# A change to a kernel

A Trainium2 kernel in raw Bass. Each change is traced through the code before it is run; then its result is given, and at the end why.

## The inputs

From the reference program:

~~~python
kernel_name = 'mk_flamingo_gated_d1_seqx_r8_ee8ec2'
~~~

The reference program's inputs, by name, type and shape:

~~~text
x: float32 [32, 128, 128]
ctx_1024: float32 [32, 128, 128]
g_xattn: float32 [1]
g_ffn: float32 [1]
L0_xattn_Wqkv: float32 [128, 384]
L0_xattn_bqkv: float32 [384]
L0_xattn_Wqkv_aux: float32 [128, 384]
L0_xattn_bqkv_aux: float32 [384]
L0_xattn_Wo: float32 [128, 128]
L0_xattn_bo: float32 [128]
L0_xattn_g: float32 [16]
L0_ffn_gate_w: float32 [64, 128]
L0_ffn_gate_bias: float32 [64]
L0_ffn_We_gate: float32 [64, 128, 64]
L0_ffn_We_up: float32 [64, 128, 64]
L0_ffn_We_down: float32 [64, 64, 128]
L0_ffn_Ws_gate: float32 [128, 64]
L0_ffn_Ws_up: float32 [128, 64]
L0_ffn_Ws_down: float32 [64, 128]
~~~

## The kernel

This version passes the check below. Parts that the changes do not touch are left out, as marked.

~~~python
from contextlib import ExitStack
import concourse.bass as bass
from concourse import mybir
F32 = mybir.dt.float32
F32R = mybir.dt.float32r
BF16 = mybir.dt.bfloat16
FP16 = mybir.dt.float16
ALU = mybir.AluOpType
ACT = mybir.ActivationFunctionType
AXX = mybir.AxisListType.X
P = 128
H, DH = 16, 8
# ... lines 13 to 18 left out
SCORE_ROWS = ((0, ROWS_S), (64, 68 + ROWS_S))
SHIFTED_ROWS = ((0, 64), (64, 68 + ROWS_S))
# ... lines 21 to 25 left out
HPU = 4
UNITS = 2 * H // HPU
ROUNDS = UNITS // 2
E, F = 64, 64
NG, TG, TK = 8, 4, 8
ROUTE_SCALE = 2.5
LOW, MARK, LOWER, HIGH = -3.0e38, -3.2e38, -3.4e38, 3.0e38
class Map:
    def __init__(self, nc, base, end):
        self.nc, self.at, self.end = nc, base, end
    def __call__(self, name, shape, dt):
# ... lines 37 to 39 left out
        t = self.nc.alloc_sbuf_tensor_at(name, shape, dt, offset=self.at)
        self.at += (size + 31) // 32 * 32
        assert self.at <= self.end, (name, self.at, self.end)
        return t
def wait(eng, sem, value):
    if isinstance(value, int) and value <= 0:
        return
    eng.wait_ge(sem, value)
# ... lines 48 to 51 left out
def build(nc, x, ctx, g_xattn, g_ffn, Wqkv, bqkv, Wqkv_aux, bqkv_aux, Wo, bo, g_head,
          gate_w, gate_bias, We_gate, We_up, We_down, Ws_gate, Ws_up, Ws_down, out):
    NB = x.shape[0]
    CH = 2
    TC = CH * P
    base = (nc.sbuf_base + 63) // 64 * 64
    end = nc.sbuf_usable_end
    BODIES = NB // (2 * CH)
    x2d = nc.dram_tensor("x2_scratch", (NB, P, P), F32, kind="Internal").ap()
    q_d = nc.dram_tensor("q_scratch", (NB // CH, PART, P, CH, P), BF16, kind="Internal").ap()
    q0_d = nc.dram_tensor("first_q_scratch", (CH, PART, P, P), BF16, kind="Internal").ap()
    k0_d = nc.dram_tensor("first_k_scratch", (CH, PART, P, 2, P), BF16, kind="Internal").ap()
    k_d = nc.dram_tensor("k_scratch", (NB // CH, PART, P, CH, 2, P), BF16, kind="Internal").ap()
    with ExitStack() as ctx_:
# ... lines 66 to 74 left out
        keep = Map(nc, base, end)
# ... lines 76 to 80 left out
        gw_in = keep("gw_in", [E, P], F32)
        gbias = keep("gbias", [P, E], F32)
        xld = keep("xld", [P, 4, P], F32)
        g_in, xl_in = sem("gate_loaded"), sem("x2_loaded_for_norm")
        NEX = E + 2
        NP = NEX // 2
        W_BYTES = 3 * NP * P * 4
        lo_base = (end - W_BYTES) // 32 * 32
        hi_base = lo_base - W_BYTES
        w_raw = Map(nc, lo_base, end)("weights_raw", [P, 3, NP, P], F32)
        w_lo = Map(nc, lo_base, end)("weights_lo", [P, 3, NP, P], F32R)
        w_hi = Map(nc, hi_base, lo_base)("weights_hi", [P, NP, 3, P], F32R)
        w_in = [sem(f"{n}_weights_loaded") for n in ("expert", "shared", "last_expert")]
        cw_in = [sem(f"cwb_loaded{i}") for i in range(2)]
        cw_one = sem("first_pair_of_cwb_loaded")
        GP = 3
        x2_st = [sem(f"x2_stored{i}") for i in range(2)]
# ... lines 98 to 104 stand in the diff
        cwb = [m_cwb(f"cwb{i}", [P, GP, 4 * P], F32) for i in range(2)]
        v = dict(locals())
        v.update(attention(nc, sem, Map(nc, cw_end, hi_base), Map(nc, cw_base, cw_end), psum, v))
        v.update(experts(nc, sem, psum, v))
# ... lines 109 to 126 left out
def attention(nc, sem, m, m_cw, psum, v):
# ... lines 128 to 134 left out
    NEX, NP, gwT, wts_d, cw_in, cwb, GP = (v[n] for n in ("NEX", "NP", "gwT", "wts_d", "cw_in", "cwb", "GP"))
    xhi, xlo = v["xhi0"], v["xlo0"]
    NB, CH, TC = v["NB"], v["CH"], v["TC"]
    gw_in, gbias, xld, g_in, xl_in = v["gw_in"], v["gbias"], v["xld"], v["g_in"], v["xl_in"]
    NC = NB // CH
    BODY = 2 * CH
    LOOPS = NB // BODY
# ... lines 142 to 144 left out
    HH = H // 2
    x2 = [m(f"x2_{i}", [P, CH, P], F32) for i in range(2)]
    late = NC - 3
    stack_q, stack_k = [], []
    for i in range(NST):
        base = m.at
        stack_q.append(m(f"stack_q{i}", [P, HH, CH, P], BF16))
        stack_k.append(m(f"stack_k{i}", [P, HH, CH, 2, P], BF16))
        if i == late % NST:
            m_late = Map(nc, base, m.at)
# ... lines 155 to 159 left out
    x_at = m.at
    xin = [m(f"xin{i}", [P, CH, P], F32) for i in range(NX)]
    cin_at = m.at
# ... lines 163 to 171 left out
    xcT_at = m.at
# ... lines 173 to 178 left out
    mid_at = m.at
# ... lines 180 to 202 left out
    T = K * P
    EPG = E // NG
    f_xn = m_late("f_xn", [P, K, P], F32)
    f_xT = m_late("f_xT", [P, T], F32)
    f_stats = m("f_stats", [P, K, 6], F32)
    f_mv = m("f_mv", [P, K, 2], F32)
    f_var, f_negm, f_rstd, f_shift, f_mhalf, f_wsum = (m(f"f_{n}", [P, K], F32) for n in (
        "var", "negm", "rstd", "shift", "mhalf", "wsum"))
    f_sig = m_late("f_sig", [P, K, E], F32)
    f_sc_s = m_late("f_sc_s", [P, K * NG, 4], F32)
    f_top_s, f_low_s, f_low_b = (m_late(f"f_{n}", [P, K * NG, 2], F32) for n in ("top_s", "low_s", "low_b"))
    f_tb_s, f_lb_s, f_low_c, f_low_d, f_pen_s = (m_late(f"f_{n}", [P, K * NG, 1], F32) for n in (
        "tb_s", "lb_s", "low_c", "low_d", "pen_s"))
    f_masked = m_late("f_masked", [P, K, E], F32)
    f_gs = m_late("f_gs", [P, K, NG], F32)
    f_gtop = m("f_gtop", [P, K, 2, NG], F32)
    f_grest = m_late("f_grest", [P, K, NG], F32)
# ... lines 220 to 226 stand in the diff
    f_sig_p = s_bank[0][:, 0:K * E]
    f_sc_p = s_bank[0][:, K * E:K * E + 4 * GR].rearrange("p (g e) -> p g e", e=4)
    def spare(first, n):
        return s_bank[1][:, first * GR:(first + n) * GR].rearrange("p (g e) -> p g e", e=n)
# ... lines 231 to 260 left out
    st_mm, p_ok, pv_ok = sem("shifted_scores"), sem("p_ready"), sem("pv_done")
    o_ev, ot_mm, rd_ok, at_ok = sem("o_copied"), sem("o_transposed"), sem("rden_ready"), sem("att_ready")
    at_mm, at_ev, wo_mm = sem("att_transposed"), sem("attT_ready"), sem("wo_done")
    xb_ok, x2_ok = sem("xres_biased"), sem("x2_ready")
    x2_st = v["x2_st"]
    cv_hi, cv_lo = sem("weights_hi_ready"), sem("weights_lo_ready")
    fc_ok, fg_mm, fg_ev = sem("first_consts"), sem("gate_w_transposed"), sem("gate_wT_ready")
# ... lines 268 to 272 left out
    fwt_ev, fwt_st = sem("first_wT_ready"), sem("first_wT_stored")
# ... lines 274 to 281 left out
    EACH_E = 10
    FIRST_E = E // LOOPS
    LAST_E = E - FIRST_E - EACH_E * (LOOPS - 3)
    wts_v = wts_d.rearrange("c (p two) t -> c two p t", two=2)
    x2_four = x2d.rearrange("(c k) t d -> c t k d", k=K)
    SPLIT_FROM, LIGHT = 2, NC - 3
    SPLIT_AT = ([(n, c, 1 + c) for n in range(SPLIT_FROM, LIGHT) for c in range(CH)]
                + [(n, c, r) for n in (LIGHT, LIGHT + 1) for c, r in ((0, 0), (1, 0), (1, 3))]
                + [(NC - 1, c, r) for c, r in ((0, 1), (0, 2), (0, 3), (1, 0), (1, 1))])
# ... lines 291 to 308 left out
    def load_products(eng, to, rows, keys, half, width, done):
# ... lines 310 to 312 left out
        eng.dma_start(to[0:4 * DH], bass.AP(mixed.tensor, mixed.offset,
                                           [[2 * width, 2 * DH], [step * 2 * width, 2], [1, width]])).then_inc(done, 16)
        plain = own[DH:3 * DH] if keys else own[0:2 * DH]
        eng.dma_start(to[4 * DH:6 * DH], plain).then_inc(done, 16)
# ... lines 317 to 333 left out
    def one_rows(i, a):
        to = stack_k[i][:].rearrange("p h c a t -> p (h c) a t")[:, :, a, :].bitcast(F32)
        return to, kones[:, 2 * a:2 * a + 2].bitcast(F32).unsqueeze(1).to_broadcast([P, HH * CH, P // 2])
    def gate_side(eng, a):
        eng.dma_start(gc[:, a:a + 1], v["g_head"].rearrange("(h a b) -> h a b", a=1, b=1).to_broadcast([H, DH, 1])
# ... lines 339 to 342 left out
    def on_sp(sp):
# ... lines 344 to 354 left out
        def load_stack_q(n):
            s = n % NST
            wait(sp, st_mm, UNITS * CH * (n - NST + 1))
# ... lines 358 to 361 left out
        def load_stack_k(n):
            s = n % NST
            wait(sp, st_mm, UNITS * CH * (n - NST + 1))
# ... lines 365 to 377 left out
        def expert_weights(g, j):
            if g in (0, LOOPS - 2):
                e0, ne, done = ((0, FIRST_E, w_in[0]), (E - LAST_E, LAST_E, w_in[2]))[g > 0]
                q0 = e0 // 2
            else:
                e0, ne, done = EACH_E * g + (FIRST_E - EACH_E), EACH_E, w_in[0]
                q0 = EACH_E // 2 * g + (FIRST_E - EACH_E) // 2
            nq = ne // 2
            up = (v["We_gate"], v["We_up"])[j]
            sp.dma_start(w_raw[:, j].rearrange("p q (two f) -> p (q two) f", two=2)[:, e0:e0 + ne, :],
                         up[e0:e0 + ne].rearrange("e d f -> d e f")).then_inc(done, 16)
            down = v["We_down"].rearrange("(p two) f d -> two f p d", two=2)[j]
            sp.dma_start(w_raw[j * F:(j + 1) * F, 2, q0:q0 + nq, :], down[:, q0:q0 + nq, :]).then_inc(done, 16)
        def small_weights(j):
            if j == 0:
                sp.dma_start(gw_in[:], v["gate_w"]).then_inc(g_in, 16)
                sp.dma_start(gbias[:], one(v["gate_bias"]).to_broadcast([P, E])).then_inc(g_in, 16)
            else:
                sp.dma_start(w_raw[:, 0, NP - 1, 0:F], v["Ws_gate"]).then_inc(w_in[1], 16)
                sp.dma_start(w_raw[:, 0, NP - 1, F:P], v["Ws_up"]).then_inc(w_in[1], 16)
                for part in range(2):
                    sp.dma_start(w_raw[part * F:(part + 1) * F, 2, NP - 1, :], v["Ws_down"]).then_inc(w_in[1], 16)
# ... lines 400 to 407 left out
        sp.dma_start(tg_f[:], one(v["g_ffn"]).to_broadcast([P, 1])).then_inc(gate_in, 16)
        sp.dma_start(bo_row[:], one(v["bo"]).to_broadcast([P, P])).then_inc(wo_in, 16)
# ... lines 410 to 425 left out
        def body(g, last):
            for j in range(2):
                n, i = 2 * g + j, j
                if n + 4 < NC:
# ... lines 430 to 448 left out
                if n + 3 < NC:
# ... lines 450 to 460 left out
        sp.wait_ge(fwt_ev, 1)
        sp.dma_start(wts_d[0], f_wT[:]).then_inc(fwt_st, 16)
        sp.wait_ge(fwt_st, 16)
        sp.wait_ge(lo_ok, SPLITS * NC)
        for i in range(2):
            sp.wait_ge(q_st[i], 16 * (NC // 2 - 1 + i))
            sp.wait_ge(k_st[i], 16 * (NC // 2 - 1 + i))
        for gr, q0, q1, done in ((0, 0, 1, cw_one), (0, 1, GP, cw_in[0]), (1, 0, GP, cw_in[1])):
            if gr == 1:
                sp.wait_ge(cw_in[0], 32)
            for half in range(2):
                sp.dma_start(cwb[gr][half * F:(half + 1) * F, q0:q1, :],
                             wts_v[0][half][GP * gr + q0:GP * gr + q1].unsqueeze(0).to_broadcast([F, q1 - q0, T])
                             ).then_inc(done, 16)
        store_x2(NC - 1, 1)
    def on_pool(pool):
# ... lines 477 to 500 left out
        def split(n, half, c):
            e, i = SPLITS * n + half * (c + 1), n % 2
            at = slice(0, TC) if half == 0 else slice(c * TC, (c + 1) * TC)
            src = (full_q[:].rearrange("p c t -> p (c t)"), full_k[:].rearrange("p c a t -> p (c a t)"))[half][:, at]
            hi, mid, low = ((parts_q, parts_k)[half][i][:, (Q_AT, K_AT)[half][s], at] for s in range(PART))
            unit = ones[:, 0:1].to_broadcast([P, TC])
            wait(pool, (q_ev, ka_ev)[half], n + 1)
            if n == 2 and half == 0:
                for done in q_first:
                    wait(pool, done, 16)
# ... lines 511 to 528 left out
        def clear_shift(b):
            n, c = b // CH, b % CH
            wait(pool, st_mm, UNITS * (b + 1))
            none = zero[64:68, 0:1].unsqueeze(1).to_broadcast([4, HH, P // 2])
# ... lines 533 to 535 left out
        def bias_res(n):
            wait(pool, x_in[n % NX], 32 * (n // NX + 1))
            wait(pool, xn_ok, n + 1)
            pool.tensor_tensor(xin[n % NX][:], xin[n % NX][:], bo_row[:].unsqueeze(1).to_broadcast([P, CH, P]),
                               ALU.add).then_inc(xb_ok, 1)
        def clear_v(i):
            pool.memset(V[i][:], 0.0).then_inc(v_zero, 1)
            pool.wait_ge(v_zero, 3 * i + 1)
            pool.memset(V[i][:, 0, :, :, DH], 1.0).then_inc(v_zero, 1)
            pool.memset(V[i][:, 1, :, :, 2 * DH + 1], 1.0).then_inc(v_zero, 1)
        clear_v(0)
# ... lines 547 to 556 stand in the diff
        split(1, 1, 1)
        pool.wait_ge(rstd_ok, 3)
        pool.wait_ge(cstep_v, 4)
        pool.wait_ge(wo_in, 16 * 3)
        for half in range(2):
            pool.tensor_tensor(wo[:, half, :], wo[:, half, :], gc[:, half:half + 1].to_broadcast([P, P]),
                               ALU.mult).then_inc(wo_ok, 1)
        pool.wait_ge(wo_ok, 2)
        for half in range(2):
# ... lines 566 to 571 stand in the diff
            pool.wait_ge(fvar_ok, 2)
            pool.tensor_tensor(f_rstd[:], f_var[:], f_mhalf[:], ALU.pow).then_inc(frs_ok, 1)
            pool.wait_ge(frs_ok, 1)
            pool.tensor_tensor(f_shift[:], f_negm[:], f_rstd[:], ALU.mult).then_inc(frs_ok, 1)
# ... lines 576 to 579 left out
        def weights_done(n):
            return sum(at[0] <= n if n >= LIGHT else at[:2] <= (n, 0) for at in SPLIT_AT)
        def body(g, left):
            for j in range(2):
                n, b = 2 * g + j, BODY * g + CH * j
                if 0 < n and b - 1 + CH * NST < NB:
                    pool.wait_ge(lo_ok, SPLITS * (n + 3))
                    clear_shift(b - 2)
                    clear_shift(b - 1)
# ... lines 589 to 599 stand in the diff
                for q in early:
                    rest_of(q)
                if n + 4 < NC:
                    root_and_shift(n + 4)
                for q in range(weights_done(n - 1) + len(early), weights_done(n)):
                    rest_of(q)
                if n + 3 < NC:
# ... lines 607 to 611 left out
    def on_act(act):
        gate_side(act, 0)
        act.dma_start(tg_x[:], one(v["g_xattn"]).to_broadcast([P, 1])).then_inc(gate_in, 16)
# ... lines 615 to 619 left out
        act.activation(out_by_width(wqk[:, 0, :]), by_width(wqkv[:, 0, :]), ACT.Copy).then_inc(wqk_ok, 1)
        act.activation(out_by_width(wqk[:, 1, :]), by_width(wqkv[:, 1, :]), ACT.Copy).then_inc(wqk_ok, 1)
        act.activation(out_by_width(wqk[:, 2, :]), by_width(wqkva[:, 1, :]), ACT.Copy).then_inc(wqk_ok, 1)
        def clear_stack_q(i):
            return act.activation(stack_q[i][:].rearrange("p h c t -> p (h c t)").bitcast(F32),
                                  zero[:, 0:1].to_broadcast([P, HH * TC // 2]), ACT.Copy)
        def clear_last_stack():
            act.wait_ge(kones_rows, 1)
            clear_stack_q(NST - 1)
            for a in range(2):
                one_col = kones[:, 2 * a:2 * a + 2].bitcast(F32).unsqueeze(1).unsqueeze(1).to_broadcast([P, HH, CH, P // 2])
                ins = act.activation(stack_k[NST - 1][:, :, :, a, :].bitcast(F32), one_col, ACT.Copy)
# ... lines 632 to 637 left out
        def evac_t(n, i):
            wait(act, t_mm, n + 1)
            act.activation(xcT[i][:].rearrange("p a t -> p (a t)"), misc[1][:], ACT.Copy).then_inc(t_ev, 1)
# ... lines 641 to 653 left out
        def copy_v(n, i):
            wait(act, v_mm, n + 1)
            for a in range(2):
                c0 = a * (DH + 1)
                ins = act.activation(V[i][:, a, :, :, c0:c0 + DH],
                                     misc[0][:, a * TC:(a + 1) * TC].rearrange("p (c h d) -> p c h d", h=H, d=DH),
                                     ACT.Copy)
# ... lines 661 to 664 left out
        def exps(b, r):
            pair = ROUNDS * b + r
            wait(act, st_mm, 2 * (pair + 1))
# ... lines 668 to 677 left out
        def copy_o(b, par):
            wait(act, pv_ok, UNITS * (b + 1))
            wait(act, ot_mm, b)
            act.activation(osb[:].rearrange("p u q -> p (u q)"), o_bank[par][:], ACT.Copy).then_inc(o_ev, 1)
        def copy_att(b, par):
            wait(act, at_mm, b + 1)
            wait(act, wo_mm, b)
            act.activation(attT[:].rearrange("p a q -> p (a q)"), o_bank[par][:, 0:2 * P], ACT.Copy).then_inc(at_ev, 1)
        def high_of(q):
            act.activation(pair_hi(q), pair_raw(q), ACT.Copy).then_inc(cv_hi, 1)
        def first_gate():
            act.wait_ge(fg_mm, 1)
            act.activation(gwT[:], misc[0][:, 0:E], ACT.Copy).then_inc(fg_ev, 1)
# ... lines 691 to 696 left out
        def first_operand():
            act.wait_ge(fxt_mm, 1)
            act.activation(xhi[:], misc[0][:], ACT.Copy).then_inc(fhi_ok, 1)
        def first_xT():
            act.activation(f_xT[:], misc[0][:], ACT.Copy).then_inc(fxT_ok, 1)
        def first_exp():
            act.wait_ge(flg_mm, 1)
            act.activation(f_sig[:].rearrange("p k e -> p (k e)"), misc[1][:, 0:K * E], ACT.Exp,
# ... lines 705 to 712 stand in the diff
        act.wait_ge(c_in, 16 * 3)
        copy_q(0)
        copy_k(0)
        evac_t(1, 1)
# ... lines 717 to 719 left out
        act.activation(*one_rows(1, 0), ACT.Copy).then_inc(stack_clear, 1)
        copy_q(1)
        act.activation(*one_rows(1, 1), ACT.Copy).then_inc(stack_clear, 1)
# ... lines 723 to 735 left out
        def body(g, left):
            last, before_last = left == 0, left == 1
            for k in range(BODY):
                b, n, i, odd = BODY * g + k, 2 * g + k // CH, k // CH, k % CH
                first = b == 0
                more = not (last and i == 1)
                late = last or (before_last and k == BODY - 1)
                for r in range(ROUNDS):
# ... lines 744 to 748 left out
                    if odd and r == 0 and n + 3 < NC:
# ... lines 750 to 752 left out
                    if (odd, r) == (0, 3) and more:
# ... lines 754 to 756 left out
                    if odd and r == 1 and n + 3 < NC:
# ... lines 758 to 760 left out
                    if not odd and r == 2 and n + 3 < NC:
                        evac_t(n + 3, 1 - i)
                    if (n, odd, r) in SPLIT_AT:
                        q = SPLIT_AT.index((n, odd, r))
                        if 2 * q + 1 < E - LAST_E:
# ... lines 766 to 768 left out
                        if q == (E - LAST_E) // 2:
                            act.wait_ge(w_in[2], 16 * 4)
                        high_of(q)
                    if odd and r == 3 and n + 4 < NC:
# ... lines 773 to 792 left out
    def on_dve(dve):
# ... lines 794 to 843 left out
        def maxima(b, par, u):
            wait(dve, s_mm, UNITS * b + u + 1)
# ... lines 846 to 858 left out
        def minus_max(b, par, turned):
            wait(dve, mx_ok, UNITS * (b + 1))
# ... lines 861 to 875 left out
        def normalise(b, par):
# ... lines 877 to 881 left out
            nc.vector.tensor_tensor(
                att[:].rearrange("q a h d -> q h a d"),
                o[:, :, 0:2 * (DH + 1)].rearrange("q h (a e) -> q h a e", a=2)[:, :, :, 0:DH],
                rden[:].unsqueeze(3).to_broadcast([P, H, 2, DH]), ALU.mult).then_inc(at_ok, 1)
        def residual(b, n, i, odd):
            wait(dve, wo_mm, b + 1)
            wait(dve, xb_ok, n + 1)
# ... lines 889 to 910 left out
        def first_route(part):
            done = lambda k: dve.wait_ge(frt, k)
# ... lines 913 to 918 left out
            if 0 < part < 1:
                dve.wait_ge(fs_ok, 1)
                cols = slice(int(4 * part - 1) * E, int(4 * part) * E)
                nc.vector.reciprocal(sig[:, cols], sig[:, cols]).then_inc(fs_ok, 1)
            if part == 1:
                dve.wait_ge(fs_ok, 4)
                nc.vector.reciprocal(sig[:, 3 * E:], sig[:, 3 * E:]).then_inc(fs_ok, 1)
                dve.wait_ge(fs_ok, 5)
                logit = sig.rearrange("p (k g h e) -> p k g h e", k=K, g=NG, h=2)
                bias = gbias[:].unsqueeze(1).to_broadcast([P, K, E]).rearrange("p k (g h e) -> p k g h e", g=NG, h=2)
# ... lines 929 to 931 left out
            if part == 2:
                done(2)
# ... lines 934 to 937 left out
            if part == 3:
                done(6)
# ... lines 940 to 943 left out
            if part == 4:
                done(10)
# ... lines 946 to 949 left out
            if part == 5:
                done(14)
                tt(f_low_c[:], f_lb_p, f_lb_s[:], ALU.max).then_inc(frt, 1)
                done(15)
                tt(f_low_d[:], f_mid_c, f_low_c[:], ALU.max).then_inc(frt, 1)
                done(16)
                tt(f_gs[:].rearrange("p k g -> p (k g)"), f_top_c[:, :, 0], f_low_d[:, :, 0], ALU.add).then_inc(frt, 1)
            if part == 6:
                done(17)
                for k in range(K):
                    ins = nc.vector.max(f_gtop[:, k, 0, :], f_gs[:, k, :])
                ins.then_inc(frt, 1)
            if part == 7:
                done(18)
                for k in range(K):
                    ins = nc.vector.match_replace(out=f_grest[:, k, :], in_to_replace=f_gtop[:, k, :, 0:TG],
# ... lines 966 to 1001 left out
            if part == 13:
# ... lines 1003 to 1005 left out
                tt(f_wnorm[:], f_wsel[:], f_wsum_p.unsqueeze(2).to_broadcast([P, K, E]), ALU.mult).then_inc(frw_ok, 1)
        def split(n, i, half, c):
            e = SPLITS * n + half * (c + 1)
            at = slice(0, TC) if half == 0 else slice(c * TC, (c + 1) * TC)
# ... lines 1010 to 1085 left out
    def on_pe(pe):
# ... lines 1087 to 1119 left out
        def scores(b, u, j):
            n, c = b // CH, b % CH
            h = S_HEAD[u] + j
            if j == 0:
                wait(pe, mx_ok, UNITS * b + u - 1)
            at = slice(*SCORE_ROWS[h // HH])
# ... lines 1126 to 1129 left out
        def first_scores(b, r):
            pair = ROUNDS * b + r
            wait(pe, mx_ok, 2 * (pair - 1))
            for u in (2 * r, 2 * r + 1):
                for j in range(2):
# ... lines 1135 to 1137 left out
                    at = slice(*SCORE_ROWS[h // HH])
# ... lines 1139 to 1142 left out
        def shifted(b, u, j):
            n, c = b // CH, b % CH
            if b == 0 and u == 0 and j == 0:
                wait(pe, mx_ok, 2 * UNITS - 2)
# ... lines 1147 to 1151 left out
            at = slice(*SHIFTED_ROWS[h // HH])
            ins = nc.tensor.matmul(st_bank[u % 2][:, j * P:(j + 1) * P], k_of(n)[at, h % HH, c, a, :],
                                   q_of(n)[at, h % HH, c, :], start=True, stop=True)
            if j == HPU - 1:
                ins.then_inc(st_mm, 1)
# ... lines 1157 to 1188 left out
        def first_turn_gate():
            pe.wait_ge(g_in, 32)
            pe.wait_ge(v_ev, NC - 1)
            nc.tensor.transpose(misc[0][:, 0:E], gw_in[:], ident[0:E, 0:E]).then_inc(fg_mm, 1)
        def first_turn_x():
            pe.wait_ge(v_ev, NC)
# ... lines 1195 to 1198 left out
        def first_logits():
            pe.wait_ge(fxT_ok, 1)
            wait(pe, nm_ev, NB - 1)
            for k in range(K):
                ins = nc.tensor.matmul(misc[1][:, k * E:(k + 1) * E], f_xT[:, k * P:(k + 1) * P], gwT[:],
                                       start=True, stop=True)
            ins.then_inc(flg_mm, 1)
        def first_turn_w():
            pe.wait_ge(flo_ok, 1)
            pe.wait_ge(frw_ok, 1)
            for k in range(K):
                ins = nc.tensor.transpose(misc[0][0:E, k * P:(k + 1) * P], f_wnorm[:, k, :], ident[:])
# ... lines 1211 to 1251 left out
        def body(g, left):
            last, before_last = left == 0, left == 1
            for k in range(BODY):
                b, n, i, odd = BODY * g + k, 2 * g + k // CH, k // CH, k % CH
                first, second = b == 0, b < 2
                more = not (last and i == 1)
                one_more, two_more = not (last and k == BODY - 1), not (last and k >= BODY - 2)
                late = last or (before_last and k == BODY - 1)
                for r in range(ROUNDS):
# ... lines 1261 to 1272 left out
                    if r == 1 and late and one_more:
                        wait(pe, nm_ev, b + 1)
                        if b == NB - 2:
# ... lines 1276 to 1282 left out
                    if r == 2 and not odd and n + 3 < NC:
# ... lines 1284 to 1287 left out
                    if r == 2 and odd and n + 3 < NC:
# ... lines 1289 to 1291 left out
                    for u in (2 * r, 2 * r + 1):
                        if u >= LAG:
                            weighted(b, odd, u - LAG, n, i)
                        elif not first:
                            weighted(b - 1, 1 - odd, u + UNITS - LAG, n if odd else n - 1, i if odd else 1 - i)
# ... lines 1297 to 1299 left out
                    if r == 0 and odd and n + 3 < NC:
                        wait(pe, v_ev, n + 2)
                        project_qk(n + 3, 1 - i)
                    if (odd, r) == (0, 0) and more:
                        if last:
                            pe.wait_ge(fg_ev, 1)
                        if first or last:
                            wait(pe, ka_ev, min(n + 3, NC))
# ... lines 1308 to 1311 left out
                    if odd and r == 3 and n < NC - 3:
                        wait(pe, ka_ev, min(n + 4, NC))
# ... lines 1314 to 1326 left out
        for u in range(LAG):
            weighted(NB - 1, 1, u + UNITS - LAG, NC - 1, 1)
        return turn_o, turn_att, out_proj
    late_tiles = dict(xn=f_xn, xT=f_xT, wT=f_wT, stats=f_stats, mv=f_mv, var=f_var, rstd=f_rstd, mhalf=f_mhalf,
                      sc_s=f_sc_s, top_s=f_top_s, low_s=f_low_s, low_b=f_low_b, tb_s=f_tb_s, lb_s=f_lb_s,
                      low_c=f_low_c, low_d=f_low_d, pen_s=f_pen_s, gs=f_gs, gtop=f_gtop, grest=f_grest,
                      masked=f_masked, best=f_best, rep=f_rep, wsum=f_wsum, negm=f_negm, nshift=f_shift)
    return dict(late_tiles=late_tiles, hhi_at=hhi_at, hlo_at=hlo_at, mid_at=mid_at, x_at=x_at, cin_at=cin_at,
                xcT_at=xcT_at, fwt_ev=fwt_ev, fwt_st=fwt_st, x2_ok=x2_ok, attention_sp=on_sp, attention_pool=on_pool,
                attention_act=on_act, attention_dve=on_dve, attention_pe=on_pe)
def experts(nc, sem, psum, v):
# ... lines 1338 to 1340 left out
    gwT, wts_d = v["gwT"], v["wts_d"]
    NEX, NP, NB = v["NEX"], v["NP"], v["NB"]
    gbias, xl_in, cw_in, cwb, GP = v["gbias"], v["xl_in"], v["cw_in"], v["cwb"], v["GP"]
    cw_one = v["cw_one"]
    K = 4
    T = K * P
    NCH = NB // K
    LOOPS = NCH // 2
    LAG = 4
    GROUPS = NP // GP
    EPG = E // NG
    RS, RH = 3, 6
    xld = v["xld"]
    t_ = v["late_tiles"]
    xn, xT, wT, stats, mv, var, rstd, mhalf = (t_[n] for n in ("xn", "xT", "wT", "stats", "mv", "var", "rstd", "mhalf"))
# ... lines 1356 to 1359 left out
    def room(at, size):
        return Map(nc, at, at + size)
    KB = 1024
    hhi = [room(v["hhi_at"] + 2 * KB * i, 2 * KB)(f"hhi{i}", [P, T], F32R) for i in range(RH)]
    hlo = [room(v["hlo_at"] + 2 * KB * i, 2 * KB)(f"hlo{i}", [P, T], F32R) for i in range(RH)]
    mid = room(v["mid_at"], 18 * KB)
    s_buf = [mid(f"silu{i}", [P, T], F32) for i in range(RS)]
    a_buf = [mid(f"act{i}", [P, T], F32) for i in range(RS)]
    h_buf = [mid(f"hid{i}", [P, T], F32) for i in range(RS)]
    over_x = room(v["x_at"], 6 * KB)
    x2c = over_x("x2c", [P, K, P], F32)
    xhi = [v["xhi0"], over_x("xhi1", [P, T], F32R)]
    xlo = [v["xlo0"], over_x("xlo1", [P, T], F32R)]
    ysb = room(v["cin_at"], 2 * KB)("ysb", [P, T], F32)
    over_xcT = room(v["xcT_at"], 4 * KB)
    osb = [over_xcT(f"osb{i}", [P, K, P], F32) for i in range(2)]
    x2_ok, fwt_ev, fwt_st = v["x2_ok"], v["fwt_ev"], v["fwt_st"]
    g_bank, u_bank, y_bank, misc = psum[0:2], [psum[2], psum[3], psum[6]], psum[4:6], psum[7]
    GR = K * NG
    sig_at = [b[:, 0:K * E] for b in y_bank]
    sc_p = [b[:, K * E:K * E + 4 * GR].rearrange("p (g e) -> p g e", e=4) for b in y_bank]
# ... lines 1381 to 1385 left out
    wts_v = wts_d.rearrange("c (p two) t -> c two p t", two=2)
# ... lines 1387 to 1393 left out
    wt_mm, wt_ev, wt_st = sem("weights_transposed"), sem("wT_ready"), sem("wT_stored")
    g_mm, u_mm, s_ok, a_ok, h_ok = (sem(n) for n in ("gate_mm", "up_mm", "silu_ready", "act_ready", "hid_ready"))
    hh_ok, hl_ok, dn_mm = sem("hid_hi"), sem("hid_lo"), sem("down_mm")
# ... lines 1397 to 1400 left out
    H2 = T // 2
# ... lines 1402 to 1405 left out
    R_STEPS = 26
    def on_sp(sp):
# ... lines 1408 to 1411 left out
            wait(sp, out_ok, c)
            sp.dma_start(x2c[:], x2_v[c]).then_inc(x2_in, 16)
        def store_w(c):
            wait(sp, wt_ev, c)
# ... lines 1416 to 1425 stand in the diff
            sp.dma_start(out_v[c], osb[i][:]).then_inc(o_st[i], 16)
        def body(g, last):
            for j in range(2):
                c = 2 * g + j
                first = isinstance(c, int) and c == 0
                more = not (last and j == 1)
                for gr in range(2, GROUPS):
                    load_cwb(c, gr, (GROUPS * j + gr) % 2)
                    if gr == F_GROUP:
                        if first:
                            for i in range(2):
                                sp.wait_ge(v["x2_st"][i], 16 * (NB // 4))
# ... lines 1438 to 1442 left out
                if more:
                    store_w(c + 1)
                    for gr in range(2):
                        load_cwb(c + 1, gr, (GROUPS * (j + 1) + gr) % 2)
# ... lines 1447 to 1450 left out
        for half in range(2):
            at = slice(2 * half, 2 * half + 2)
            sp.wait_ge(last_done, half + 1)
            sp.dma_start(out_v[NCH - 1][:, at], osb[1][:, at]).then_inc(o_st[1], 16)
        sp.wait_ge(o_st[0], 16 * (NCH // 2))
        sp.wait_ge(o_st[1], 16 * (NCH // 2 + 1))
    def on_pool(pool):
# ... lines 1458 to 1463 left out
        def hidden(n, q, j, g):
            slot = (GROUPS * j + q // GP) % 2
            wait(pool, a_ok, n + 1)
# ... lines 1467 to 1469 left out
            if q == (1 if first and q < GP else q // GP * GP):
                wait(pool, cw_in[slot], 32 * (GROUPS * g + (GROUPS * j + q // GP) // 2 + 1))
            wait(pool, hl_ok, n + 1 - RS)
            k = (NP * j + q) % RS
            pool.tensor_tensor(h_buf[k][:], a_buf[k][:], cwb[slot][:, q % GP, :], ALU.mult).then_inc(h_ok, 1)
        def body(g, last):
            for j in range(2):
# ... lines 1477 to 1483 stand in the diff
        with pool.Fori(1, LOOPS - 1) as g:
            body(g, False)
        body(LOOPS - 1, True)
    def on_act(act, copy_o, copy_att):
# ... lines 1488 to 1494 left out
        def operands(c, i):
            wait(act, xt_mm, c)
            wait(act, g_mm, NP * (c - 1))
            act.activation(xhi[i][:], misc[:], ACT.Copy).then_inc(xhi_ok, 1)
            wait(act, lg_mm, c - 1)
            act.activation(xT[:], misc[:], ACT.Copy).then_inc(xT_ok, 1)
        def sigmoids(c, i):
            wait(act, lg_mm, c)
            wait(act, y_ev, c - 1)
            if isinstance(c, int) and c == 1:
                act.wait_ge(x2_ok, NB)
            act.activation(sig_at[i], misc[:, 0:K * E], ACT.Sigmoid).then_inc(sig_ok, 1)
        def evac_w(c):
            wait(act, wt_mm, c)
# ... lines 1509 to 1515 stand in the diff
            if k % NP == NP - 1:
# ... lines 1517 to 1527 stand in the diff
            act.activation(ysb[:], y_bank[i][:], ACT.Copy).then_inc(y_ev, 1)
        def body(g, last):
            for j in range(2):
                c = 2 * g + j
                first = isinstance(c, int) and c == 0
                more = not (last and j == 1)
                ahead = 0 if first else EARLIER
                for q in range(NP):
                    n, k = NP * c + q, NP * j + q
                    if first and q == 0:
# ... lines 1538 to 1546 stand in the diff
                        if q == P_NORM:
                            norm(c + 1)
                        if q == P_OPER - ahead:
                            operands(c + 1, 1 - j)
                        if q == P_SIG - ahead:
                            sigmoids(c + 1, 1 - j)
                        if q == P_WEV - ahead:
                            evac_w(c + 1)
        body(0, False)
        with act.Fori(1, LOOPS - 1) as g:
# ... lines 1557 to 1563 stand in the diff
            at = slice(H2 * half, H2 * (half + 1))
            act.activation(ysb[:, at], y_bank[1][:, at], ACT.Copy).then_inc(last_copied, 1)
    def on_dve(dve, normalise, residual):
        def norm_stats(c, part):
            if part < 2:
# ... lines 1569 to 1587 left out
        def route(c, i, part):
            done = lambda k: wait(dve, rt, R_STEPS * (c - 1) + k)
# ... lines 1590 to 1592 left out
            if part == 0:
                wait(dve, sig_ok, c)
                logit = sig.rearrange("p (k g h e) -> p k g h e", k=K, g=NG, h=2)
                bias = gbias[:].unsqueeze(1).to_broadcast([P, K, E]).rearrange("p k (g h e) -> p k g h e", g=NG, h=2)
# ... lines 1597 to 1599 left out
            if part == 1:
                done(2)
# ... lines 1602 to 1605 left out
            if part == 2:
                done(6)
# ... lines 1608 to 1611 left out
            if part == 3:
                done(10)
# ... lines 1614 to 1617 left out
            if part == 4:
                done(14)
                tt(low_c[:], lb_p, lb_s[:], ALU.max).then_inc(rt, 1)
                done(15)
                tt(low_d[:], mid_c, low_c[:], ALU.max).then_inc(rt, 1)
                done(16)
# ... lines 1624 to 1635 left out
            if part == 7:
                done(19)
                nc.vector.tensor_scalar(pen_p[:, :, 0], grest[:].rearrange("p k g -> p (k g)"), MARK, LOW,
                                        ALU.is_gt, ALU.mult).then_inc(rt, 1)
                done(20)
# ... lines 1641 to 1643 left out
                pen = lambda t: by_k(t).to_broadcast([P, K, NG, 4])
                tt(m8[:, :, :, 1], by_k(sc_s[:]), pen(pen_p), ALU.add).then_inc(rt, 1)
                done(21)
# ... lines 1647 to 1659 left out
            if part == 10:
                done(25)
# ... lines 1662 to 1664 left out
            if part == 11:
                done(26)
# ... lines 1667 to 1669 left out
                                        ).then_inc(rd_ok, 1)
            if part == 12:
                wait(dve, rd_ok, 3 * (c - 1) + 2)
                nc.vector.reciprocal(wsum_p, wsum_p).then_inc(rd_ok, 1)
# ... lines 1674 to 1690 stand in the diff
                                    ALU.subtract).then_inc(hl_ok, 1)
        def finish(c, c2, i):
            wait(dve, yt_mm, c + 1)
            wait(dve, x2_in, 16 * (c + 1))
# ... lines 1695 to 1698 left out
        def body(g, last):
            for j in range(2):
                c = 2 * g + j
                first = isinstance(c, int) and c == 0
                more = not (last and j == 1)
                ahead = 0 if first else EARLIER
                for q in range(NP):
# ... lines 1706 to 1716 stand in the diff
                        if q == P_OPER - ahead:
                            oper_lo(c + 1, 1 - j)
                        if 0 <= q + ahead - P_ROUTE < ROUTE_PARTS:
                            route(c + 1, 1 - j, q + ahead - P_ROUTE)
# ... lines 1721 to 1728 left out
        for q in range(2):
            hid_lo(NP * NCH - 2 + q, 2 * NP - 2 + q)
        wait(dve, x2_in, 16 * NCH)
        wait(dve, o_st[1], 16 * (LOOPS - 1))
        for half in range(2):
            at = slice(H2 * half, H2 * (half + 1))
            dve.wait_ge(last_turned, half + 1)
            nc.vector.scalar_tensor_tensor(out=osb[1][:].rearrange("p k d -> p (k d)")[:, at], in0=last_bank[half][:, 0:H2],
                                           scalar=tg_f[:, 0:1], in1=x2c[:].rearrange("p k d -> p (k d)")[:, at],
                                           op0=ALU.mult, op1=ALU.add).then_inc(last_done, 1)
    def on_pe(pe, turn_o, turn_att, out_proj):
# ... lines 1740 to 1744 left out
        def logits(c):
            wait(pe, xT_ok, c)
            wait(pe, xlo_ok, c)
            for k in range(K):
                ins = nc.tensor.matmul(misc[:, k * E:(k + 1) * E], xT[:, k * P:(k + 1) * P], gwT[:],
# ... lines 1750 to 1755 left out
        def turn_w(c):
            for k in range(K):
                ins = nc.tensor.transpose(misc[0:E, k * P:(k + 1) * P], wnorm[:, k, :], ident[:])
# ... lines 1759 to 1770 left out
        def gate_up(n, k, q, i):
            if q == NP - 1:
                wait(pe, a_ok, n - 2)
# ... lines 1774 to 1777 left out
            wait(pe, a_ok, n - 2)
            three(u_bank[k % 3][:], parts(q, 1), xhi[i][:], xlo[i][:], True, True).then_inc(u_mm, 1)
        def down(n, k, q, i):
            wait(pe, hl_ok, n + 1)
            if q == NP - 1:
                both, (hi, lo) = hhi[k % RH][:], parts(q, 2)
# ... lines 1784 to 1786 left out
            three(y_bank[i][:], parts(q, 2), hhi[k % RH][:], hlo[k % RH][:],
                  q == 0, q == NP - 1).then_inc(dn_mm, 1)
        def body(g, last):
            for j in range(2):
                c = 2 * g + j
                first = isinstance(c, int) and c == 0
                more = not (last and j == 1)
                ahead = 0 if first else EARLIER
                for q in range(NP):
                    n, k = NP * c + q, NP * j + q
                    if q == P_WT - ahead and more:
                        before_turn_w(c + 1)
                    if first and q == 2:
                        pe.wait_ge(fwt_ev, 1)
                    gate_up(n, k, q, j)
                    if first and q == 0:
                        turn_o(NB - 1, 1)
                    if first and q == 1:
                        turn_att(NB - 1, 1)
                    if first and q == 2:
                        out_proj(NB - 1, 1)
                    if q == LAG and isinstance(c, int) and c < 2:
                        pe.wait_ge(x2_ok, NB - 1 + c)
# ... lines 1810 to 1815 left out
                    if q == F_TURN - ahead and not first:
                        if more:
                            wait(pe, sig_ok, c + 1)
                        turn_y(c - 1)
                    if more:
                        if q == P_TURN - ahead:
                            wait(pe, wt_ev, c)
# ... lines 1823 to 1831 left out
        for q in range(LAG):
            down(NP * NCH - LAG + q, 2 * NP - LAG + q, NP - LAG + q, 1)
        wait(pe, out_ok, NCH - 1)
        wait(pe, a_ok, NP * NCH)
        for half in range(2):
# ... lines 1837 to 1846 left out
def kernel(**inputs):
# ... lines 1848 to 1853 left out
    for name in _INS:
        a = _np.ascontiguousarray(inputs[name])
        arrays[f"in_{name}_dram"] = a
        args.append(nc.dram_tensor(f"in_{name}_dram", a.shape, _mybir.dt.from_np(a.dtype), kind="ExternalInput").ap())
    for i, (shape, dtype) in enumerate(_OUTS):
        dt = _mybir.dt.from_np(_np.dtype(dtype))
        args.append(nc.dram_tensor(f"out_{i}_dram", shape, dt, kind="ExternalOutput").ap())
# ... lines 1861 to 1864 left out
~~~

## The check

Each version is built for the chip and then run in the instruction-level simulator with its race detector on. The run must end, and the outputs must be finite and agree with the reference within bounds. A version can fail by a data race, a semaphore race, a deadlock, NaN or inf, wrong values, a read of memory that it has not written, or a refusal by the build. The simulator fills memory that was never written with NaN and refuses most reads of bytes that still belong to an earlier tile.

## Change 1, to the kernel above

~~~diff
--- before.py
+++ after.py
@@ -98,7 +98,7 @@
         xhi0 = keep("xhi0", [P, 4 * P], F32R)
         xlo0 = keep("xlo0", [P, 4 * P], F32R)
         gwT = keep("gwT", [P, E], F32)
-        wts_d = nc.dram_tensor("wts_scratch", (NB // 4, NEX, 4 * P), F32, kind="Internal").ap()
+        wts_d = nc.dram_tensor("wts_scratch", (NB // 4, E, 4 * P), F32, kind="Internal").ap()
         cw_base = keep.at
         cw_end = cw_base + 2 * GP * 4 * P * 4
         m_cwb = Map(nc, cw_base, cw_end)
@@ -220,7 +220,7 @@
     f_best = m_late("f_best", [P, K, TK], F32)
     f_rep = m_late("f_rep", [P, K, E], F32)
     f_wsel, f_wnorm = f_masked, f_rep
-    f_wT = m_late("f_wT", [NEX, T], F32)
+    f_wT = m_late("f_wT", [E, T], F32)
     warm = m("warm", [P, 1], F32)
     s_bank, st_bank, o_bank, misc = psum[0:2], psum[2:4], psum[4:6], psum[6:8]
     GR = K * NG
@@ -547,10 +547,6 @@
         root(0)
         pool.wait_ge(xn_ok, 1)
         root(1)
-        clear_v(1)
-        pool.memset(f_mhalf[:], -0.5).then_inc(fc_ok, 1)
-        pool.wait_ge(fc_ok, 1)
-        pool.memset(f_gtop[:], HIGH).then_inc(fc_ok, 1)
         pool.wait_ge(xn_ok, 2)
         root(2)
         pool.wait_ge(lo_ok, SPLITS * 2 - 1)
@@ -566,6 +562,10 @@
             pool.tensor_tensor(wob[:, half, :], wo[:, half, :], bv[:, half:half + 1].to_broadcast([P, P]),
                                ALU.mult).then_inc(wo_ok, 1)
         pool.wait_ge(wo_ok, 4)
+        clear_v(1)
+        pool.memset(f_mhalf[:], -0.5).then_inc(fc_ok, 1)
+        pool.wait_ge(fc_ok, 1)
+        pool.memset(f_gtop[:], HIGH).then_inc(fc_ok, 1)
         pool.wait_ge(fc_ok, 2)
         splits(2)
         def first_root():
@@ -589,11 +589,6 @@
                 if n == 0:
                     pool.wait_ge(bo_ok, 1)
                 bias_res(n)
-                if n == NC - 2:
-                    pool.wait_ge(st_mm, UNITS * b)
-                    pool.wait_ge(xb_ok, n + 1)
-                    pool.memset(f_wT[E:NEX, :], 1.0).then_inc(fc_ok, 1)
-                    pool.wait_ge(fc_ok, 3)
                 if left == 1 and j == 1:
                     first_root()
                 early = [q for q in range(weights_done(n - 1), weights_done(n)) if SPLIT_AT[q][0] < n]
@@ -705,8 +700,7 @@
                            scale=-1.0).then_inc(fe_ok, 1)
         def first_wT():
             act.wait_ge(fwt_mm, 1)
-            act.wait_ge(fc_ok, 3)
-            act.activation(f_wT[0:E, :], misc[0][0:E, :], ACT.Copy).then_inc(fwt_ev, 1)
+            act.activation(f_wT[:], misc[0][0:E, :], ACT.Copy).then_inc(fwt_ev, 1)
         evac_t(0, 0)
         clear_stack_q(0).then_inc(stack_clear, 1)
         clear_stack_q(1).then_inc(stack_clear, 1)
@@ -1416,10 +1410,11 @@
             sp.dma_start(wts_d[c], wT[:]).then_inc(wt_st, 16)
             wait(sp, wt_st, 16 * c)
         def load_cwb(c, gr, slot):
-            wait(sp, h_ok, NP * c + GP * (gr - 1))
+            wait(sp, h_ok, (NP - 1) * c + (GP * (gr - 1) if gr else -2))
+            q0, q1 = GP * gr, min(GP * (gr + 1), NP - 1)
             for half in range(2):
-                sp.dma_start(cwb[slot][half * F:(half + 1) * F, :, :],
-                             wts_v[c][half][GP * gr:GP * (gr + 1)].unsqueeze(0).to_broadcast([F, GP, T])
+                sp.dma_start(cwb[slot][half * F:(half + 1) * F, 0:q1 - q0, :],
+                             wts_v[c][half][q0:q1].unsqueeze(0).to_broadcast([F, q1 - q0, T])
                              ).then_inc(cw_in[slot], 16)
         def store_out(c, i):
             wait(sp, out_ok, c + 1)
@@ -1477,7 +1472,7 @@
                 c = 2 * g + j
                 if not (last and j == 1) and not (isinstance(c, int) and c == 0):
                     root(c + 1)
-                for q in range(NP):
+                for q in range(NP - 1):
                     hidden(NP * c + q, q, j, g)
         root(1)
         body(0, False)
@@ -1509,7 +1504,7 @@
             if isinstance(c, int) and c == 1:
                 act.wait_ge(fwt_st, 16)
             wait(act, wt_st, 16 * (c - 1))
-            act.activation(wT[0:E, :], misc[0:E, :], ACT.Copy).then_inc(wt_ev, 1)
+            act.activation(wT[:], misc[0:E, :], ACT.Copy).then_inc(wt_ev, 1)
         def silu(n, k):
             wait(act, g_mm, n + 1)
             wait(act, a_ok, n + 1 - RS)
@@ -1517,11 +1512,14 @@
                 act.activation(s_buf[k % RS][F:P], u_bank[k % 3][0:F], ACT.Silu).then_inc(s_ok, 1)
             else:
                 act.activation(s_buf[k % RS][:], g_bank[k % 2][:], ACT.Silu).then_inc(s_ok, 1)
-        def hid_hi(n, k):
-            at = slice(F if k % NP == NP - 1 else 0, P)
-            wait(act, h_ok, n + 1)
+        def hid_hi(n, k, done):
             wait(act, dn_mm, n + 1 - RH)
-            act.activation(hhi[k % RH][at], h_buf[k % RS][at], ACT.Copy).then_inc(hh_ok, 1)
+            if k % NP == NP - 1:
+                wait(act, a_ok, n + 1)
+                act.activation(hhi[k % RH][F:P], a_buf[k % RS][F:P], ACT.Copy).then_inc(hh_ok, 1)
+                return
+            wait(act, h_ok, done)
+            act.activation(hhi[k % RH][:], h_buf[k % RS][:], ACT.Copy).then_inc(hh_ok, 1)
         def copy_y(c, i):
             wait(act, dn_mm, NP * (c + 1))
             wait(act, yt_mm, c)
@@ -1538,9 +1536,13 @@
                         copy_o(NB - 1, 1)
                     if first and q == 1:
                         copy_att(NB - 1, 1)
-                    silu(n, k)
+                    end = not more and q == NP - 1
+                    if not end:
+                        silu(n, k)
                     if not (first and q < 2):
-                        hid_hi(n - 2, k - 2)
+                        hid_hi(n - 2, k - 2, (NP - 1) * c + max(q - 1, 0))
+                    if end:
+                        silu(n, k)
                     if q == F_COPY and not first:
                         copy_y(c - 1, 1 - j)
                     if more:
@@ -1557,7 +1559,7 @@
             body(g, False)
         body(LOOPS - 1, True)
         for q in range(2):
-            hid_hi(NP * NCH - 2 + q, 2 * NP - 2 + q)
+            hid_hi(NP * NCH - 2 + q, 2 * NP - 2 + q, (NP - 1) * NCH)
         wait(act, dn_mm, NP * NCH)
         wait(act, yt_mm, NCH - 1)
         for half in range(2):
@@ -1674,17 +1676,17 @@
                 wait(dve, rd_ok, 3 * (c - 1) + 3)
                 wait(dve, wt_mm, c - 1)
                 tt(wnorm[:], wsel[:], wsum_p.unsqueeze(2).to_broadcast([P, K, E]), ALU.mult).then_inc(w_ok, 1)
-        def act_up(n, k, ups):
+        def act_up(n, k, ups, hidden):
             at = slice(F if k % NP == NP - 1 else 0, P)
             wait(dve, s_ok, n + 1)
             if k % NP < NP - 1:
                 wait(dve, u_mm, ups + 1)
-            wait(dve, h_ok, n + 1 - RS)
+            wait(dve, h_ok, hidden)
             nc.vector.tensor_tensor(a_buf[k % RS][at], s_buf[k % RS][at], u_bank[k % 3][at], ALU.mult).then_inc(a_ok, 1)
         def hid_lo(n, k):
             wait(dve, hh_ok, n + 1)
             if k % NP == NP - 1:
-                nc.vector.tensor_tensor(hhi[k % RH][0:F], h_buf[k % RS][F:P], hhi[k % RH][F:P].bitcast(F32),
+                nc.vector.tensor_tensor(hhi[k % RH][0:F], a_buf[k % RS][F:P], hhi[k % RH][F:P].bitcast(F32),
                                         ALU.subtract).then_inc(hl_ok, 1)
                 return
             nc.vector.tensor_tensor(hlo[k % RH][:], h_buf[k % RS][:], hhi[k % RH][:].bitcast(F32),
@@ -1706,11 +1708,15 @@
                     n, k = NP * c + q, NP * j + q
                     if first and q == 0:
                         normalise(NB - 1, 1)
-                    act_up(n, k, (NP - 1) * c + q)
+                    end = not more and q == NP - 1
+                    if not end:
+                        act_up(n, k, (NP - 1) * c + q, (NP - 1) * c + q + 1 - RS + (q < RS - 1))
                     if first and q == 1:
                         residual(NB - 1, NB // 2 - 1, 1, 1)
                     if not (first and q < 2):
                         hid_lo(n - 2, k - 2)
+                    if end:
+                        act_up(n, k, (NP - 1) * c + q, (NP - 1) * c + q + 1 - RS + (q < RS - 1))
                     if q == F_OUT - ahead and not first:
                         finish(c - 1, g - 1 + j, 1 - j)
                     if more:
~~~

### Trace

1. The hunks, in order.
- `wts_d` shrinks from NEX=66 to E=64 rows.
- `f_wT` becomes [64, T].
- Pool prologue: `clear_v(1)` and the memsets of `f_mhalf` and `f_gtop` move from before `xn_ok` 2 to after `wo_ok` 4.
- Pool body: the 1.0 memset of `f_wT[E:NEX]` goes, with its waits on `st_mm`, `xb_ok` and `fc_ok` 3.
- Act `first_wT`: the `fc_ok` 3 wait goes.
- `load_cwb`: `h_ok` scale 32 per chunk, last group shortened.
- Pool `hidden` runs for q=0..31.
- `evac_w` writes all of `wT`.
- `hid_hi` gets `done`, and for q=32 reads `a_buf` after `a_ok`.
- Act body: new argument, and swapped order at the final q.
- The Act tail passes `(NP - 1) * NCH`.
- `act_up` gets its `h_ok` value as an argument; `hid_lo` at q=32 reads `a_buf`.
- DVE body: new argument and the same swap at the end.

2. Constants: NP=33, GP=3, GROUPS=11, RS=3, RH=6, F=64. Both 33 and 66 divide by 3, and 66 by 6, so slot numbers stay continuous over chunks. Pool now raises `h_ok` 32 times per chunk; `a_ok`, `hh_ok`, `hl_ok` and `s_ok` still rise 33 times.

3. Shapes. `wts_v` turns 64 rows into 32 pairs. The prologue loads read pairs 0..5. `wts_d[0] <- f_wT[:]` and `wts_d[c] <- wT[:]` are both 64 x 512, and `misc[0:E, :]` matches as a source. `load_cwb` with gr=10 gives q0=30, q1=min(33, 32)=32: destination `cwb[slot][.., 0:2, :]`, source two pairs, broadcast [F, 2, T]. Pool at q=30, 31 reads columns 0 and 1 only. Every byte read is loaded.

4. Can `load_cwb` overwrite a slot still in use? Slot parity is (11j+gr)%2, so the previous user is two groups back.
- gr=0 of chunk c: group 9 of c-1, q=27..29, finished at 32(c-1)+30 = 32c-2. The printed constant is -2.
- gr=1: group 10 of c-1, finished at 32c; the formula gives 32c+0.
- gr=2: group 0, 32c+3; the formula agrees.
- gr=10: group 8, q=24..26, 32c+27; the formula agrees.

At c=0, gr=2 the wait is 3. `cw_in` still gains 32 per load, with 11 loads per slot per body. Pool waits at q=0, 3, ..., 30, the same as before, and a load is issued only after a multiply that itself waited for the slot's previous load. Two loads of one slot are never in flight together. Closed.

5. Does `hid_hi` wait for the right multiply? In iteration q it handles n-2.
- q=2: item 0 needs 32c+1; `max(1,0)` gives 32c+1.
- q=32: item 30 needs 32c+31; matches.
- q=0 of chunk c: item 31 of c-1 needs 32c; `max(-1,0)` gives 32c.
- q=1: item 32 of c-1 takes the `a_ok` branch, since (k-2)%33 = 32 for k=1 and k=34, and `done` is unused.

Tail: item 31 uses 32*NCH, correct, and item 32 uses `a_ok`. Negative k is safe: -2%6=4=64%6, -2%3=1=64%3.

6. `a_buf` reuse. `act_up` at item q overwrites the item three back. The wait is 32c+q-2, plus 1 when q<2.
- q=0: previous is item 30 of c-1, needs 32c-1; given 32c-1.
- q=1: previous 31, needs 32c; given 32c.
- q=2: previous item 32, which Pool no longer reads; given 32c, which still covers the older Pool reads of rows 0:F (item 29).
- q=32: previous item 29, needs 32c+30; given.

Is Act's new read of item 32 finished before q=2 overwrites it? DVE runs `hid_lo` for item 32 in iteration q=1, after `wait(dve, hh_ok, n + 1)` there, and Act raises that count on the copy which reads `a_buf`. So Act's read is ordered before `act_up` at q=2. DVE's own read at q=1 precedes the write on the same queue; the Trainium skill describes that queue as strict FIFO, with a flush before the next op. Its warning on same-engine hazards concerns reading after writing.

7. That read-after-write does arise: `act_up(32)` writes `a_buf[F:P]` and `hid_lo(32)` on DVE reads it. The chain is `a_ok` n+1, then Act's `hid_hi` wait on `a_ok` n+1, then `hh_ok`, then DVE's wait. A semaphore path orders it. Both SBUF inputs, `a_buf[F:P]` and `hhi[F:P]`, start at partition 64, so they share a quadrant. `act_up` for item 32 writes rows F:P, exactly those read.

8. `h_buf`: Pool at item n waits `hl_ok` n-2. At q=2 this demands `hid_lo` of item 32 of c-1, done in DVE iteration q=1, whose `act_up` needs only `h_ok` 32c. No circle. The value written to `hhi` for item 32 is `a_buf` rather than `a_buf` times 1.0, the same number. The `dn_mm` n+1-RH wait still guards `hhi`.

9. The swap at the final q=32. Act: `hid_hi(30)` needs `h_ok` 32c+31; Pool's item 30 needs `a_ok` of item 30 and `hl_ok` through item 27, both earlier. Then `silu(32)`. DVE: `hid_lo(30)` needs only that `hid_hi`, then `act_up(32)` needs `s_ok`. PE's gate and up for item 32 want `a_ok` at n-2, satisfied by iteration 31. No cycle. `end` is False in looped bodies, where the order is the former one.

10. The removed `f_wT` memset. Its waits protected the memset over the reused stack slot. `first_wT` now writes 64 rows after `fwt_mm`; PE raises that behind the score matmuls and after `frw_ok`. Rows 64:66 have no reader left in `wts_d`. `fc_ok` ends at 2; printed waits are on 1 and 2 only.

11. The moved prologue block. `f_mhalf` is read by Pool after `pool.wait_ge(fc_ok, 2)`, still below the memsets. `f_gtop` is first written on DVE by part 6, far into the run. `clear_v(1)` waits `v_zero` 4, met by its own memset after `clear_v(0)`'s three. Could Act need `v_zero` 6 before Pool passes `lo_ok` 5? Split 1 needs `copy_q(1)` and the K copy of n=1. `copy_q(1)` is printed soon after `evac_t(1,1)`; where the K copy and V copies stand relative to the `v_zero` wait is left out (717-719, 723-735). No printed line makes the cycle. `rstd_ok`, `cstep_v` and `wo_in` show no printed tie to V.

12. Other waits on `h_ok` could sit in left-out lines; none of the printed ones keeps the scale of 33. Space does not grow.

13. Weighing: all new counts agree at first, middle and last trips. The riskiest new access is the read of `a_buf` for item 32 by Act and DVE, closed by `wait(dve, hh_ok, n + 1)` before `act_up` at q=2. The remaining doubt is a hang from the later `clear_v(1)`, which the printed lines do not show. The forecast is a pass.

Verdict before the run: it passes the check (chance of passing: 80 in 100).

### Result

The version failed with a data race.

~~~text
RaceCondition: Single-core race (core 0)
WRITE(act2_167) without proper synchronization with prior op READ(act2_167) which is DVE instruction #780, but this WRITE is only synchronized with DVE instructions through #776.
Prior Instruction I-7094 : DVE TensorTensor wait:S[hid_hi]>=33 out=[dt.float32r@hhi2_152_set:[[512, 64], [1, 512]]] in=[dt.float32@act2_167_set+32768:[[512, 64], [1, 512]], dt.float32@hhi2_152_set+32768:[[512, 64], [1, 512]]] op=AluOpType.subtract  update:S[hid_lo]++1
Current Instruction I-7098 : DVE TensorTensor wait:S[hid_ready]>=32 out=[dt.float32@act2_167_set:[[512, 128], [1, 512]]] in=[dt.float32@silu2_164_set:[[512, 128], [1, 512]], dt.float32@bank4_set+1024:[[2048, 128], [1, 512]]] op=AluOpType.mult  update:S[act_ready]++1
~~~

## Trying a fix

The prior line, I-7094, is `hid_lo` for item 32: it waits `hid_hi` 33, raises `hid_lo`, and reads `act2` as DVE #780. The current line, I-7098, is `act_up` for item 35, chunk 1 with q=2: it waits `hid_ready` 32 and writes all of `act2`. DVE is synchronized only through #776. Step 6 relied on queue order here, which the detector does not accept. Before the change only Pool read `a_buf`, and `h_ok` covered it; the new `a_buf` operand in `hid_lo` set the race off. `hh_ok` 33 covers Act's read only. The repair must supply completion of `hid_lo` for item 32, which is `hl_ok` at n+1-RS = 33 for n=35. It belongs in `act_up`, before its write, and only at q=2. Every chunk from 1 on repeats the slip, and this covers them all; no other printed place shows it.

~~~diff
--- before.py
+++ after.py
@@ -1683,4 +1683,6 @@
                 wait(dve, u_mm, ups + 1)
             wait(dve, h_ok, hidden)
+            if k % NP == RS - 1:
+                wait(dve, hl_ok, n + 1 - RS)
             nc.vector.tensor_tensor(a_buf[k % RS][at], s_buf[k % RS][at], u_bank[k % 3][at], ALU.mult).then_inc(a_ok, 1)
         def hid_lo(n, k):
~~~

The added wait asks for `hl_ok` NP*c at q=2, raised by the very `hid_lo` that reads item 32 in iteration q=1, earlier in DVE's program. It therefore cannot make a circle, and in chunk 0 its value is 0 and it is skipped. No count or space changes. The remaining risk is a left-out line that still uses the old scale of `h_ok`, or a later race hidden by this one; the other printed counts agree. Chance of passing: 84 in 100.

The patched version passed the check.

The pass confirms that a wait on `hl_ok` at q=2 gives the detector the order it lacked, and that the rest of the change holds; it does not show behaviour on a chip, where the patched version was not run. It cures the race and keeps the change whole. The same wait could stand in DVE's body before the call.

## Why change 1 failed

The message shows the checker's deciding rule: a write must be synchronized with an earlier read, and program order on DVE is not enough. In `act_up` for item 35, the waits on `s_ok`, `u_mm` and `h_ok` do not carry the completion of `hid_lo` for item 32. Before the change `hid_lo` read `h_buf`, and Pool's `h_ok` count guarded each reuse of `a_buf`.

On a chip the skill's held-instruction model orders the pair. `hid_lo(32)` starts its SBUF inputs in quadrant 2 and `act_up` in quadrant 0, so `act_up`, or an earlier instruction that changes that quadrant, starts only after the read finished. By that model only the checker objects; not run.

The trace in hindsight. Step 6 reached the exact pair and closed it with "DVE's own read at q=1 precedes the write on the same queue". It took strict FIFO plus the flush for an order. The skill's page on the Vector engine, which describes that flush, also says that an instruction which is not held starts earlier, and the step never tested whether this one is held. Nor did it ask which semaphore that `hid_lo` raises and `act_up` waits on: `hl_ok` appears in no wait of `act_up` in the failing version.

The old form paired every DVE reuse of `a_buf` with a Pool read and its `h_ok` count, a hint that each new reader needs a count too.

Step 8 found the right `hl_ok` wait, but on Pool's item at q=2, which itself waits for the new `act_up`. Step 13 repeated the error: `hh_ok` orders Act's read, not DVE's. The slot and count sums in steps 4 and 5 hold.

To carry over. When a change moves a read to another buffer and so removes the engine whose count guarded its reuse, list every new reader, those on the writer's own engine included, and name the semaphore wait or explicit drain, or the chain of waits, that covers each before the overwrite. For this checker Vector queue order alone does not close a write after a read.
